# A change to a kernel

A Trainium2 kernel in raw Bass. Each change is traced through the code before it is run; then its result is given, and at the end why.

## The inputs

From the reference program:

~~~python
kernel_name = 'mk_prb_d2_jaxref_r4_d24a75'
~~~

The reference program's inputs, by name, type and shape:

~~~text
L0_attn_x: float32 [2, 2048, 256]
L0_attn_Wq: float32 [256, 256]
L0_attn_bq: float32 [256]
L0_attn_Wk: float32 [256, 256]
L0_attn_bk: float32 [256]
L0_attn_Wv: float32 [256, 256]
L0_attn_bv: float32 [256]
L0_attn_gamma: float32 [256]
L0_attn_beta: float32 [256]
L0_ffn_Wr: float32 [256, 8]
L0_ffn_br: float32 [8]
L0_ffn_W1: float32 [8, 256, 256]
L0_ffn_b1: float32 [8, 256]
L0_ffn_W2: float32 [8, 256, 256]
L0_ffn_b2: float32 [8, 256]
L1_attn_w_qkv: float32 [256, 768]
L1_attn_w_proj: float32 [256, 256]
L1_ffn_router_weight: float32 [16, 256]
L1_ffn_e_bias: float32 [16]
L1_ffn_gate_w: float32 [16, 128, 256]
L1_ffn_up_w: float32 [16, 128, 256]
L1_ffn_down_w: float32 [16, 256, 128]
L1_ffn_sh_gate_w: float32 [256, 256]
L1_ffn_sh_up_w: float32 [256, 256]
L1_ffn_sh_down_w: float32 [256, 256]
~~~

## The kernel

This version passes the check below. Parts that the changes do not touch are left out, as marked.

~~~python
from contextlib import ExitStack
import concourse.bass as bass
from concourse import mybir
P = 128
ALU = mybir.AluOpType
ACT = mybir.ActivationFunctionType
AX = mybir.AxisListType
F32 = mybir.dt.float32
BF16 = mybir.dt.bfloat16
I32 = mybir.dt.int32
U32 = mybir.dt.uint32
class Steps:
# ... lines 13 to 42 left out
def wait(eng, sem, value):
    if not (isinstance(value, int) and value <= 0):
        eng.wait_ge(sem, value)
# ... lines 46 to 50 left out
    for l, (acc, src, out) in each:
        lanes(l, tt, acc, src[:, :, 0:16], src[:, :, 16:32], ALU.add)
    for i in range(2, parts[0][1].shape[2] // 16):
        for l, (acc, src, out) in each:
            lanes(l, tt, acc, acc, src[:, :, 16 * i:16 * i + 16], ALU.add)
    for l, (acc, src, out) in each:
        lanes(l, tt, acc[:, :, 0:4], acc[:, :, 0:4], acc[:, :, 4:8], ALU.add)
    for l, (acc, src, out) in each:
        lanes(l, tt, acc[:, :, 8:12], acc[:, :, 8:12], acc[:, :, 12:16], ALU.add)
    for l, (acc, src, out) in each:
        lanes(l, tt, acc[:, :, 0:4], acc[:, :, 0:4], acc[:, :, 8:12], ALU.add)
    for l, (acc, src, out) in each:
        lanes(l, tt, acc[:, :, 4:6], acc[:, :, 0:4:2], acc[:, :, 1:4:2], ALU.add)
    for l, (acc, src, out) in each:
# ... lines 65 to 103 left out
def first_weights(nc, w, beta, C, E, ctx):
    K = C // P
    sb = lambda name, shape: ctx.enter_context(nc.sbuf_tensor(name, shape, F32))
# ... lines 107 to 112 left out
    def load(eng):
        eng.dma_start(wr[:], w["Wr"].rearrange("(k p) e -> p k e", p=P)).then_inc(w_in, 16)
        eng.dma_start(br[:], w["br"].unsqueeze(0)).then_inc(w_in, 16)
        for dst, name in ((wq, "Wq"), (wk, "Wk"), (wv, "Wv")):
            eng.dma_start(dst[:], w[name].rearrange("(k p) n -> p k n", p=P)).then_inc(w_in, 16)
        for dst, name in ((bq, "bq"), (bk, "bk")):
            eng.dma_start(dst[:], w[name].rearrange("(k p) -> p k", p=P),
                          allow_slow_non_contiguous=True).then_inc(w_in, 16)
        eng.dma_start(bv[:], w["bv"].unsqueeze(0).to_broadcast([P, C])).then_inc(w_in, 16)
        eng.dma_start(bt[:], beta.unsqueeze(0).to_broadcast([P, C])).then_inc(w_in, 16)
    return (wq, wk, wv, bq, bk, bv, bt, wr, br, w_in), load
def norm_and_project(nc, x_dram, xn_dram, mask_dram, kbias_dram, w, shared, load_ahead, x_space, qs_dram, ks_dram, vs_dram, ffn_dram, B, T, C, HEADS,
                     HV, ctx):
    sb = lambda name, shape, dt=F32: ctx.enter_context(nc.sbuf_tensor(name, shape, dt))
    ps = lambda name, shape, dt=F32: ctx.enter_context(nc.psum_tensor(name, shape, dt))
    sem = lambda name: nc.alloc_semaphore(name=name)
    K = C // P
    TT = 4
    CH = TT * P
    NT = B * T // P
    HT = NT // B
    N = B * T // CH
    NB = N // B
    D = C // HEADS
# ... lines 137 to 172 left out
    pq = ps("b_pq", [P, 2, CH])
# ... lines 174 to 199 left out
    with nc.Block() as block:
        @block.sync
        def _(sp):
# ... lines 203 to 209 left out
            def load_experts(b):
                sp.wait_ge(idx_ok, b + 1)
                for s in range(SLOTS):
# ... lines 213 to 218 left out
                    sp.dma_start(b2[:, n], w["b2"][bass.ds(e, 1)].to_broadcast([P, C])).then_inc(exp_in[b], 16)
            def store(c):
                b, u = divmod(c, NB)
                for i in range(4):
                    sp.wait_ge(parts_ok, c * 4 + (i + 1))
                    dst = (qs_dram, ks_dram)[i // 2]
# ... lines 225 to 232 left out
                    for to, src in rows:
                        sp.dma_start(to, src).then_inc(parts_out[i], 16)
# ... lines 235 to 250 left out
            HB = kbias_dram.shape[0] // B
            for b in range(B):
                dst = kbias_dram[b * HB:(b + 1) * HB].rearrange("h (t p) -> t h p", p=P)
                sp.dma_start(dst, kb[b * HT:(b + 1) * HT].unsqueeze(1).to_broadcast([HT, HB, P])).then_inc(stored, 16)
# ... lines 255 to 359 left out
        def _(act):
            def centre(b):
                act.wait_ge(mean_ok, b + 1)
                for t in range(b * HT, b * HT + HT):
                    nc.scalar.activation(c_[:, t, :], x[:, t, :], ACT.Identity, bias=st[:, NM, t:t + 1], scale=1.0).then_inc(centred, 1)
# ... lines 365 to 367 left out
            def quotient(t0):
                for t in (t0, t0 + 1):
                    act.wait_ge(root_ok, t // HT + 1)
                    wait(act, xn_ok, t - 3)
                    nc.scalar.activation(q0[:, t % 4, :], c_[:, t, :], ACT.Copy, scale=st[:, REC, t:t + 1]).then_inc(quot_ok, 1)
            def take_turned(n):
                act.wait_ge(t_ok, n + 1)
                for k in range(K):
                    nc.scalar.copy(xT[:, n % 2, k, :], pT[:, k, :]).then_inc(xT_ok, 1)
            def take(c):
                for i in range(4):
# ... lines 379 to 381 left out
                    nc.scalar.activation(qf[:, i, :], pq[:, i % 2, :], ACT.Relu, bias=bias,
                                         scale=0.25 if i < 2 else 1.0).then_inc(qf_ok, 1)
                    act.wait_ge(qf_ok, c * 4 + (i + 1))
                    wait(act, parts_out[i], c * 64)
                    nc.scalar.copy(parts[:, i, 0, :], qf[:, i, :]).then_inc(hi_ok, 1)
            def hidden(c):
                b = c // NB
                act.wait_ge(exp_in[b], 16 * 4 * SLOTS)
                for i in range(4):
# ... lines 391 to 395 left out
                    nc.scalar.copy(parts[:, i, 1, :], r[:, i, :]).then_inc(mid_ok, 1)
# ... lines 397 to 426 left out
        def _(dve):
# ... lines 428 to 487 left out
            def biased(c):
                wait(dve, va_ok, c * 2)
                for i in range(2):
                    dve.wait_ge(pv_ok, c * 4 + (i + 1))
                    tt(vb[:, i], pv[:, i], bv[:].unsqueeze(1).to_broadcast([P, 2, C]), ALU.add).then_inc(vb_ok, 1)
            def output(c):
# ... lines 494 to 500 left out
                for i in range(2):
                    dve.wait_ge(pv_ok, c * 4 + (2 + i + 1))
                    stt(fo[:, c % 2, 2 * i:2 * i + 2, :], pv[:, i], 0.5,
                        b2h[:, b:b + 1, :].to_broadcast([P, 2, C]), ALU.mult, ALU.add).then_inc(fo_ok, 1)
# ... lines 505 to 539 left out
def attention(nc, qs_dram, ks_dram, vs_dram, kbias_dram, mask_dram, att_dram, slots_dram, x_dram, xn_dram, ffn_dram, gamma, x1_dram,
              ahead_a, ahead_r, B, T, C, HEADS, HV, ctx):
    sb = lambda name, shape, dt=F32: ctx.enter_context(nc.sbuf_tensor(name, shape, dt))
    ps = lambda name, shape, dt=F32: ctx.enter_context(nc.psum_tensor(name, shape, dt))
    sem = lambda name: nc.alloc_semaphore(name=name)
    D = C // HEADS
# ... lines 546 to 549 left out
    KT = T // P
# ... lines 551 to 568 left out
    NG, N1 = len(groups), len(first)
# ... lines 570 to 574 left out
    width = [sum(p[2] for p in g[1]) + 64 for g in groups]
# ... lines 576 to 578 left out
    def plan():
# ... lines 580 to 644 left out
    TT, NCH, NQB = 4, KT // 4, NQ // B
# ... lines 646 to 648 left out
    mean, diff, var, root, one, scale = (sb(f"c_{n}", [P, KT]) for n in ("mean", "diff", "var", "root", "one", "scale"))
# ... lines 650 to 687 left out
    with nc.Block() as block:
        @block.sync
        def _(sp):
# ... lines 691 to 714 left out
            sp.dma_start(G[:], gamma.unsqueeze(0).to_broadcast([P, C])).then_inc(g_in, 16)
# ... lines 716 to 718 left out
            for kind, n, a, hh in steps:
# ... lines 720 to 723 left out
                elif kind == "values" and a == NG - 1 and n + 2 < NQ:
                    sp.wait_ge(values_ok, (n + 1) * NG)
# ... lines 726 to 731 left out
        def _(pool):
# ... lines 733 to 781 left out
            for n in range(NQ):
                pool.wait_ge(values_ok, (n + 1) * NG)
# ... lines 784 to 796 left out
        def _(pe):
# ... lines 798 to 811 left out
            for kind, n, a, hh in steps:
# ... lines 813 to 845 left out
                elif kind == "values":
# ... lines 847 to 851 left out
                    pe.wait_ge(exp_ok, (n * NG + a + 1) * HQ)
                    for kt, q0, qn, at in pieces:
                        for h in range(HQ):
                            mm = nc.tensor.matmul(po[HV * h:HV * h + HV, q0:q0 + qn], vh[:, s, kt, h, :],
                                                  prob[:, a % NP, h, at:at + qn], start=(kt == 0),
                                                  stop=(a in last and kt == pieces[-1][0]),
                                                  tile_position=(0, HV * h))
# ... lines 859 to 866 left out
        def _(act):
            for kind, n, g, hh in steps:
# ... lines 869 to 873 left out
                if hh == 0:
                    wait(act, values_ok, n * NG + g - (NP - 1))
                nc.scalar.activation(prob[:, g % NP, hh, 0:w], pst[:, u % NS, 0:w], ACT.Exp).then_inc(exp_ok, 1)
        @block.vector
        def _(dve):
# ... lines 879 to 885 left out
            def ahead_statistics(src, i):
                for t in (2 * i, 2 * i + 1):
                    ins = nc.vector.bn_stats(stats[:, t, :], src[:, t, :])
# ... lines 889 to 901 left out
            def ahead_scale():
# ... lines 903 to 907 left out
                step_a(nc.vector.reciprocal(scale[:], one[:]))
            def ahead_normalise(src, i):
                for t in (2 * i, 2 * i + 1):
                    ins = ts(A_[:, t, :], src[:, t, :], mean[:, t:t + 1], scale[:, t:t + 1], ALU.subtract, ALU.mult)
                if i == KT // 2 - 1:
                    step_a(ins)
            def ahead_residual(c, i):
                if i == 0:
                    if c == 0:
                        dve.wait_ge(g_in, 16)
                    step_a(tt(ahead_a[:, c], ahead_a[:, c], G[:].unsqueeze(1).to_broadcast([P, TT, C]), ALU.mult))
# ... lines 919 to 921 left out
            H = KT // 2
            def ahead(i):
# ... lines 924 to 927 left out
                elif i == H:
                    ahead_variance(1e-8)
                elif i == H + 1:
                    ahead_scale()
                elif i < 2 * H + 2:
                    ahead_normalise(A_, i - H - 2)
                elif i < 3 * H + 2:
                    ahead_residual(*divmod(i - 2 * H - 2, 2))
                elif i < 4 * H + 2:
                    ahead_statistics(R_, i - 3 * H - 2)
                elif i == 4 * H + 2:
                    ahead_variance(1e-5)
                elif i == 4 * H + 3:
# ... lines 941 to 943 left out
            LAST = max(j for j, s in enumerate(steps) if s[0] in ("first", "max", "rows"))
            tall = [2] * H + [6, 9] + [2] * H
            tall = tall + [4] * H + tall
            after = [j for j, s in enumerate(steps) if s[0] == "score" and j > LAST]
            due = {j: sum(tall) * (i + 1) / (len(after) - 10) for i, j in enumerate(after)}
            slices = used = 0
            for j, (kind, n, a, hh) in enumerate(steps):
# ... lines 951 to 956 left out
                if kind == "first":
# ... lines 958 to 967 left out
                    else:
                        nc.vector.tensor_reduce(mx[:, fh:fh + 2, qt, part], pf[:, slot, :, 0:kn], AX.X, ALU.max).then_inc(max_ok, 1)
                elif kind == "max":
                    of, base = slice(4 * a, 4 * a + 4), (n * NB + a) * 5
                    if hh == 0:
                        dve.wait_ge(max_ok, n * N1 + done_at[a] + 1)
                        nc.vector.tensor_reduce(nm[:, :, of], mx[:, :, of, :], AX.X, ALU.max).then_inc(chain, 1)
# ... lines 975 to 978 left out
                    elif hh == 2:
                        nc.vector.tensor_copy(msp[:, :, 0, :], nm[:, :, of]).then_inc(chain, 1)
                    elif hh == 3:
                        tt(nr[:, :, of], nm[:, :, of], msp[:, :, 0, :], ALU.subtract).then_inc(chain, 1)
                    elif hh == 4:
                        nc.vector.tensor_copy(msp[:, :, 1, :], nr[:, :, of]).then_inc(chain, 1)
                    elif hh == 5:
                        tt(msp[:, :, 2, :], nr[:, :, of], msp[:, :, 1, :], ALU.subtract).then_inc(split_ok, 1)
                elif kind == "rows":
# ... lines 988 to 990 left out
                elif kind == "take":
                    dve.wait_ge(values_ok, n * NG + (last[a] + 1))
                    wait(dve, turn_ok, n * NB + a)
                    nc.vector.tensor_copy(osb[:], po[:]).then_inc(take_ok, 1)
                elif kind == "turn":
# ... lines 996 to 1005 left out
                    dst = att[:, n % 2, a * 4:a * 4 + 4, :].rearrange("p t (h d) -> p t h d", d=D)
                    tt(dst, o[:, :, :, 0:D], rec[:].unsqueeze(3).to_broadcast([P, 4, HQ, D]), ALU.mult).then_inc(att_ok, 1)
            assert slices == len(tall) == 5 * H + 4
def join_and_project(nc, x_dram, xn_dram, att_dram, ffn_dram, gamma, x1_dram, rows_dram, turned_dram, wqkv, router_w, ahead, QT, KT,
                     V1, QL, KL, prob, spare, B, T, C, M, ctx):
    sb = lambda name, shape, dt=F32: ctx.enter_context(nc.sbuf_tensor(name, shape, dt))
    ps = lambda name, shape, dt=F32: ctx.enter_context(nc.psum_tensor(name, shape, dt))
    sem = lambda name: nc.alloc_semaphore(name=name)
    K, TT = C // P, 4
    CH = TT * P
# ... lines 1016 to 1035 left out
    pq = ps("e_pq", [P, 2, CH])
# ... lines 1037 to 1056 left out
    N = B * NCH
# ... lines 1058 to 1064 left out
    with nc.Block() as block:
        @block.sync
        def _(sp):
# ... lines 1068 to 1081 left out
            sp.dma_start(G[:], gamma.unsqueeze(0).to_broadcast([P, C])).then_inc(w_in, 16)
# ... lines 1083 to 1100 left out
        def _(act):
# ... lines 1102 to 1106 left out
            def normalise(i, src, dst, done):
                def body(m):
# ... lines 1109 to 1113 left out
                    for t in range(TT):
                        ins = nc.scalar.activation(dst[:, s, t, :], src[:, s, t, :], ACT.Identity, bias=nb[:, i, s, t:t + 1],
                                                   scale=nq[:, i, s, t:t + 1])
                    ins.then_inc(done, 1)
                return body
            def take(n):
# ... lines 1120 to 1123 left out
                nc.scalar.copy(xs[:, n % 2], pT[:]).then_inc(xs_ok, 1)
            def take_queries(n):
# ... lines 1126 to 1128 left out
                for i in range(2):
                    act.wait_ge(pq_ok, n * 4 + (i + 1))
                    nc.scalar.activation(QT[:, b * K + i, u * CH:(u + 1) * CH], pq[:, i, :], ACT.Copy,
                                         scale=0.25).then_inc(q_ok, 1)
                for i in range(2):
                    act.wait_ge(pq_ok, n * 4 + (2 + i + 1))
                    nc.scalar.copy(KT[:, b * K + i, u * CH:(u + 1) * CH], pq[:, i, :]).then_inc(k_ok, 1)
            def take_values(n):
                b, u = divmod(n, NCH)
                for i in range(2):
                    act.wait_ge(pv_ok, n * 2 + (i + 1))
                    dst = V1[:, b, :, u * TT + 2 * i:u * TT + 2 * i + 2, :].rearrange("p q t e -> p t q e")
                    nc.scalar.copy(dst, pv[:, i].rearrange("p t (q e) -> p t q e", q=NP)).then_inc(v_ok, 1)
# ... lines 1142 to 1155 left out
        def _(pe):
            pe.wait_ge(id_ok, 1)
            def turn(n):
                wait(pe, xs_ok, n)
                if n < NCH:
                    src = ahead[:, n]
                else:
                    pe.wait_ge(y1_ok, n - NCH + 1)
                    src = y1[:, n % 2]
                for k in range(K):
                    for t in range(TT):
                        mm = nc.tensor.transpose(pT[:, k, t * P:(t + 1) * P], src[:, t, k * P:(k + 1) * P], ident[:])
                mm.then_inc(turn_ok, 1)
            def products(n):
# ... lines 1170 to 1173 left out
                for i in range(4):
# ... lines 1175 to 1178 left out
                    for k in range(K):
                        mm = nc.tensor.matmul(pq[:, i % 2, :], w[:, k, i * P:(i + 1) * P], xs[:, s, k, :],
# ... lines 1181 to 1200 left out
            for i in range(2 * K):
                for k in range(K):
                    mm = nc.tensor.matmul(pq[:, 0, i * P:(i + 1) * P], w[:, k, i * P:(i + 1) * P], xl[:, k, :], start=(k == 0),
# ... lines 1204 to 1206 left out
        def _(dve):
# ... lines 1208 to 1210 left out
            def statistics(step, src, i, s, eps):
                for t in range(TT):
                    ins = nc.vector.bn_stats(stats[:, i, t, :], src[:, t, :])
# ... lines 1214 to 1245 left out
            def sum_up(m):
# ... lines 1247 to 1253 left out
                step(tt(o[:, s], o[:, s], G[:].unsqueeze(1).to_broadcast([P, TT, C]), ALU.mult))
# ... lines 1255 to 1262 left out
            def pool_rows(n):
                b, u = divmod(n, NCH)
                dve.wait_ge(xs_ok, n + 1)
                for k in range(K):
                    nc.vector.tensor_reduce(xl[:, k, b * M + u * (CH // L):b * M + (u + 1) * (CH // L)],
                                            xs[:, n % 2, k, :].rearrange("p (l n) -> p l n", n=L), AX.X, ALU.add).then_inc(ls_ok, 1)
            in_turn([(2, NCH, second_norm), (1, NCH, normed_attention), (0, NCH, attended), (1, N, pool_rows), (1, NCH, sum_up)])
            dve.wait_ge(lm_ok, 1)
            for i in range(2 * K):
                dst = (QL, KL)[i // K][:].rearrange("p (b k) m -> p k b m", k=K)[:, i % K]
                ts(dst, pq[:, 0, i * P:(i + 1) * P].rearrange("p (b m) -> p b m", m=M), (0.25, 1.0)[i // K], None,
                   ALU.mult).then_inc(lm_out, 1)
            dve.wait_ge(lm_out, 2 * K)
def landmarks_and_kernel3(nc, QL, KL, KS, KTb, Vb, VTb, qbd, KT, V1, tbd, second_e3t, e_bias, comb, rank, picked, ends, ahead, place, share, GR, TOPG, TOPK, SCALE, T, M, D, NPR, ctx):
    sb = lambda name, shape, dt=F32: ctx.enter_context(nc.sbuf_tensor(name, shape, dt))
    ps = lambda name, shape, dt=F32: ctx.enter_context(nc.psum_tensor(name, shape, dt))
# ... lines 1279 to 1294 left out
    pt = ps("t_pt", [P, 2, 4, P])
    pu = ps("t_pu", [P, P])
    pw = ps("t_pw", [P, 512])
    id0, id_ok, c_ok = sem("t_id0"), sem("t_id_ok"), sem("t_c_ok")
    chain_p = sem("t_chain_p")
    s3_ok, mx_ok, ex_ok, tr_ok, ta_ok, u_ok, uc_ok, w_ok, rs_ok, ts_ok, o_ok, mh_ok = (
        sem(f"t_{n}") for n in ("s3_ok", "mx_ok", "ex_ok", "tr_ok", "ta_ok", "u_ok", "uc_ok", "w_ok",
# ... lines 1302 to 1320 left out
    pairs_of = lambda i: pt[:, i].rearrange("p a b -> p (a b)")
# ... lines 1322 to 1327 left out
    d2 = sb("l_d2", [P, NPR, M])
    e2 = sb("l_e2", [P, NPR, M])
    kb = sb("l_kb", [P, NPR, P])
    mx, sm, cm = (sb(f"l_{n}", [P, NPR]) for n in ("mx", "sm", "cm"))
# ... lines 1332 to 1334 left out
    marks = pt[:].rearrange("p a b c -> p (a b c)").rearrange("p (n m) -> p n m", m=M)
    turned_marks = pt[:].rearrange("p a b c -> p (a b) c")
    HALF = NPR // 2
    DEPTH = 4
    with nc.Block() as block:
        @block.sync
        def _(sp):
            sp.dma_start(eb[:], e_bias.unsqueeze(0).to_broadcast([P, E])).then_inc(r_in, 16)
        @block.gpsimd
        def _(pool):
# ... lines 1345 to 1375 left out
            nc.gpsimd.tensor_tensor(VTb[:], e2[:], over(cm[:], M), ALU.mult)
            pool.wait_ge(kt_ok, 4)
            nc.gpsimd.tensor_tensor(Vb[:], KTb[:], over(cm[:], M), ALU.mult)
        @block.tensor
        def _(pe):
            def mark_products(n, bm, r):
                if n == 0:
                    pe.wait_ge(q_ok, BM)
                    pe.wait_ge(ks_ok, 1)
                    for a in range(NPR):
# ... lines 1386 to 1421 left out
            def turn(n, bm, r):
# ... lines 1423 to 1425 left out
                elif n == 1:
                    pe.wait_ge(cm_ok, 1)
                elif n in (2, 3):
                    pe.wait_ge(kt_ok, 2 * (n - 1))
                elif n == COUNT:
                    pe.wait_ge(taken, 1)
                turn_half(n, 0, r)
            def turn_half(n, half, r):
                wait(pe, ex_ok, n * 2 + (half + 1))
                for i in (2 * half, 2 * half + 1):
                    wait(pe, ta_ok, n * 4 + (i - 1))
                    for t in range(4):
                        k = i * 4 + t
                        mm = nc.tensor.transpose(pt[:, i % 2, t, :], e3[:, r % 2, k * P:(k + 1) * P], ident[:])
# ... lines 1440 to 1442 left out
            def values(n, bm, r):
                wait(pe, ta_ok, n * 4 + 4)
                wait(pe, uc_ok, n)
                for k in range(NT):
                    g = k % 4
                    mm = nc.tensor.matmul(pu[32 * g:32 * g + 32, :], V1[:, n, k, :], e3t[r % 2][k // (NT // 2)][:, k % (NT // 2), :], start=(k < 4),
                                          stop=(k >= NT - 4), tile_position=(0, 32 * g))
                mm.then_inc(u_ok, 1)
            def gather(n, bm, r):
# ... lines 1452 to 1455 left out
                nc.tensor.matmul(pw[:, 0:32], ttb[:], sel[:], start=True, stop=True).then_inc(w_ok, 1)
            staggered(pe, NPR, DEPTH, [(2, mark_sums), (2, mark_turn), (2, counts), (1, scores), (1, mark_products), (4, gather), (2, turn), (3, values), (2, turn_rest)], 4)
        @block.scalar
        def _(act):
            def take_turned(n, bm, r):
                wait(act, u_ok, n - 1)
                for i in (0, 1):
                    wait(act, tr_ok, n * 4 + (i + 1))
                    nc.scalar.copy(e3t[r % 2][0][:, i * 4:i * 4 + 4, :], pt[:, i % 2]).then_inc(ta_ok, 1)
            def take_rest(n, bm, r):
                for i in (2, 3):
                    wait(act, tr_ok, n * 4 + (i + 1))
                    nc.scalar.copy(e3t[r % 2][1][:, (i - 2) * 4:(i - 2) * 4 + 4, :], pt[:, i % 2]).then_inc(ta_ok, 1)
# ... lines 1469 to 1480 left out
            def place_marks(n, bm, r):
                if n == 1:
                    act.wait_ge(k2_ok, 1)
                    act.wait_ge(ones_ok, 1)
                    nc.scalar.copy(kb[0:M, :, 0:M], e2[0:M]).then_inc(bd_ok, 1)
                    nc.scalar.copy(kb[M:P, :, M:P], e2[M:P]).then_inc(bd_ok, 1)
            def take_marks(n, bm, r):
                if n in (2, 3):
                    act.wait_ge(lt_ok, n - 1)
                    part = slice((n - 2) * HALF, (n - 1) * HALF)
                    nc.scalar.copy(KTb[0:M, part], turned_marks[0:M, :, 0:M]).then_inc(kt_ok, 1)
                    nc.scalar.copy(KTb[M:P, part], turned_marks[M:P, :, M:P]).then_inc(kt_ok, 1)
            staggered(act, NPR, DEPTH, [(2, take_marks), (2, take_turned), (1, exp), (1, exp_marks), (1, place_marks), (2, take_rest)], 4)
        @block.vector
        def _(dve):
# ... lines 1496 to 1500 left out
            for bm in range(BM):
                tt(qbd[:, bm * 4:bm * 4 + 4, :].rearrange("p a (b m) -> p (a b) m", m=M),
                   qs[:, bm:bm + 1, :].to_broadcast([P, H8, M]), over(hm[:], M), ALU.mult).then_inc(q_ok, 1)
# ... lines 1504 to 1510 left out
            def group_scores():
                dve.wait_ge(r_in, 16)
                both(tt, sc[:], comb[:], eb[:].unsqueeze(1).to_broadcast([P, NR, E]), ALU.add)
                pairs = [(i, j) for i in range(EG) for j in range(i + 1, EG)]
                best = [tmp[:, l, :, 0:GR] for l in range(2)]
                for n, (i, j) in enumerate(pairs):
# ... lines 1517 to 1525 left out
            def count(val, n, items):
                for i0 in items:
                    for after in (True, False):
                        part = []
                        for l, i in enumerate((i0, i0 + 1)):
# ... lines 1531 to 1533 left out
                        for l, i, cols in part:
                            me = val[:, :, i:i + 1].to_broadcast([P, NR, cols.stop - cols.start])
# ... lines 1536 to 1541 left out
            def choose_groups():
# ... lines 1543 to 1545 left out
                both(tt, groups, groups, rank[:, 1, :, 0:GR].unsqueeze(3).to_broadcast([P, NR, GR, EG]), ALU.mult)
# ... lines 1547 to 1551 left out
            def weights():
                both(tt, comb[:], comb[:], rank[:, 1], ALU.mult)
                both(nc.vector.tensor_reduce, s1[:], comb[:], AX.X, ALU.add)
# ... lines 1555 to 1575 left out
            def count_tiles():
                both(tt, total[:], until[:, :, NR - 1:NR].to_broadcast([P, E, NR]),
                     steps_[:].unsqueeze(1).to_broadcast([P, E, NR]), ALU.is_gt)
                both(nc.vector.tensor_reduce, full[:], total[:], AX.X, ALU.add)
# ... lines 1580 to 1583 left out
            def of_choice(dst, val, k):
                both(nc.vector.scalar_tensor_tensor, by[:], rank[:, 0], float(k), val, ALU.is_equal, ALU.mult)
                both(nc.vector.tensor_reduce, dst, by[:], AX.X, ALU.add)
# ... lines 1587 to 1589 left out
            def route(n, bm, r):
                if n == 0:
                    group_scores()
                elif n == 1:
                    choose_groups()
                elif n < 2 + E // 2:
                    count(sc[:], E, [2 * (n - 2)])
                elif n == 2 + E // 2:
                    pick()
                elif n == 3 + E // 2:
                    weights()
                elif n == COUNT:
                    count_ahead()
                elif n == COUNT + 1:
                    count_tiles()
                elif n == COUNT + 2:
                    find_places(0)
                elif n == COUNT + 3:
                    of_choice(share[:, 0], comb[:], 0)
                    lanes.join(0)
            def shift_marks(n, bm, r):
                if n == 0:
                    dve.wait_ge(s2_ok, 1)
                    mark_step(nc.vector.tensor_reduce(mx[:], marks, AX.X, ALU.max))
                    tt(d2[:], marks, over(mx[:], M), ALU.subtract).then_inc(d_ok, 1)
            def normalise_marks(n, bm, r):
                if n == 0:
                    dve.wait_ge(e_ok, 1)
                    mark_step(nc.vector.tensor_reduce(sm[:], e2[:], AX.X, ALU.add))
                    mark_step(nc.vector.reciprocal(sm[:], sm[:]))
                    tt(e2[:], e2[:], over(sm[:], M), ALU.mult).then_inc(k2_ok, 1)
                elif n == 1:
                    dve.wait_ge(cs_ok, 1)
                    mark_step(nc.vector.tensor_reduce(cm[:], marks, AX.X, ALU.max))
                    nc.vector.reciprocal(cm[:], cm[:]).then_inc(cm_ok, 1)
            def maximum(n, bm, r):
                s = r % 2
                for h in range(2):
                    wait(dve, s3_ok, n * 2 + (h + 1))
                    nc.vector.tensor_reduce(nmh[:, s, h:h + 1], p3[:, h * HT:(h + 1) * HT], AX.X, ALU.max,
# ... lines 1630 to 1633 left out
            def take_values(n, bm, r):
                wait(dve, u_ok, n + 1)
                wait(dve, w_ok, n)
                nc.vector.tensor_copy(ttb[:], pu[:]).then_inc(uc_ok, 1)
            def divide(n, bm, r):
# ... lines 1639 to 1646 left out
                wait(dve, w_ok, n + 1)
                nc.vector.tensor_scalar(tsc[:], pw[:, 0:32], rs[:, s:s + 1], None, ALU.mult).then_inc(ts_ok, 1)
                wait(dve, ts_ok, n + 1)
                dst = tbd[:, bass.ds(n, 1), :][:, 0]
                nc.vector.tensor_tensor(dst.rearrange("p (h d) -> p h d", h=2), tsc[:].rearrange("p (h d) -> p h d", h=2),
                                        over(bmask[:], 16), ALU.mult).then_inc(o_ok, 1)
            staggered(dve, NPR, DEPTH, [(2, take_counts), (2, normalise_marks), (1, maximum), (1, shift_marks), (4, divide), (3, take_values), (2, route)], 4)
def scatter(nc, dst, index, src):
    return nc.gpsimd.indirect_dma_start(out=dst, out_offset=bass.IndirectOffsetOnAxis(ap=index.bitcast(U32), axis=0), in_=src,
                                        in_offset=None)
def inverse(nc, KTb, Vb, VTb, tbd, W, comb, rank, ends, ahead, place, share, owner, rows_dram, xrows, slots_dram, early, TOPK, NPR, ITERS,
            ctx):
    sb = lambda name, shape, dt=F32: ctx.enter_context(nc.sbuf_tensor(name, shape, dt))
    ps = lambda name, shape, dt=F32: ctx.enter_context(nc.psum_tensor(name, shape, dt))
# ... lines 1661 to 1668 stand in the diff
    NT = owner.shape[1]
    C = xrows.shape[2] - 16
    chain = sem("r_chain2")
    tiles_i = sb("r_tiles_i", [1, NT], I32)
    tiles_f = sb("r_tiles_f", [1, NT])
    by = sb("r_by2", [P, NR, E])
    placef = sb("r_placef2", [P, NR])
    before = sb("r_before", [1, NT, E])
    ownerf = sb("r_ownerf", [1, NT])
    consts, share_ok, tag_ok, sent = (sem(f"r_{n}") for n in ("consts2", "share_ok", "tag_ok", "sent"))
# ... lines 1679 to 1684 stand in the diff
    with nc.Block() as block:
        @block.sync
        def _(sp):
            for i, part in enumerate((slice(0, NR // 4), slice(NR // 4, NR))):
                sp.dma_start(xrows[:, part, 0:C], rows_dram.rearrange("(n p) c -> p n c", p=P)[:, part]).then_inc(rows_in[i], 16)
        @block.gpsimd
        def _(pool):
            nc.gpsimd.memset(eye[:], 0.0).then_inc(id0, 1)
            for h in range(2):
                pool.wait_ge(id0, h + 1)
# ... lines 1695 to 1701 stand in the diff
            nc.gpsimd.tensor_copy(tiles_f[:], tiles_i[:]).then_inc(consts, 1)
            nc.gpsimd.memset(xrows[:, :, C:], 0.0).then_inc(tag_ok, 1)
            pool.wait_ge(tag_ok, 1)
            for k in range(-(-early // NR)):
                if k:
                    pool.wait_ge(sent, 16 * k * NR)
                nc.gpsimd.iota(xrows[:].bitcast(I32)[:, :, C:C + 1], pattern=[[P * TOPK, NR], [1, 1]], base=k,
                               channel_multiplier=TOPK).then_inc(tag_ok, 1)
                wait(pool, share_ok, k)
                nc.gpsimd.tensor_copy(xrows[:, :, C + 1:C + 2], share[:, k].unsqueeze(2)).then_inc(tag_ok, 1)
                pool.wait_ge(tag_ok, 2 * k + 3)
                for t in range(min(NR, early - k * NR)):
                    if k == 0 and t in (0, NR // 4):
                        pool.wait_ge(rows_in[t // (NR // 4)], 16)
                    scatter(nc, slots_dram, place[:, k, t:t + 1], xrows[:, t, :]).then_inc(sent, 16)
# ... lines 1717 to 1762 stand in the diff
            lanes = Lanes(dve, chain, 2)
            tt, ts = nc.vector.tensor_tensor, nc.vector.tensor_scalar
            def both(operation, *operands):
                lanes.join(1)
                lanes(0, operation, *operands)
                lanes.last[1] = lanes.last[0]
            def of_choice(dst, val, k):
                both(nc.vector.scalar_tensor_tensor, by[:], rank[:, 0], float(k), val, ALU.is_equal, ALU.mult)
                both(nc.vector.tensor_reduce, dst, by[:], AX.X, ALU.add)
            def find_place_and_share(k):
                of_choice(placef[:], ahead[:].rearrange("p e t -> p t e"), k)
                both(nc.vector.tensor_copy, place[:, k], placef[:])
                of_choice(share[:, k], comb[:], k)
                lanes.join(0)
                dve.sem_inc(share_ok, 1)
            def compare_owners():
                dve.wait_ge(consts, 1)
                both(tt, before[:], ends[0:1, :].unsqueeze(1).to_broadcast([1, NT, E]), over(tiles_f[:], E), ALU.is_le)
            def find_owners():
                both(nc.vector.tensor_reduce, ownerf[:], before[:], AX.X, ALU.add)
# ... lines 1783 to 1803 stand in the diff
    sem = lambda name: nc.alloc_semaphore(name=name)
    assert B == 2
    K = C // P
    H8, H = P // D, C // D
    NT = T // P
    N, DEPTH = B * NT, 8
    hm = sb("k_hm", [P, H8])
    kbd = sb("k_kbd", [P, B * K, H8, M])
    ident = sb("k_ident", [P, P])
    wp = sb("k_wp", [P, K, C])
    d = sb("k_d", [P, 2, H, M])
    e = sb("k_e", [P, 2, H, M])
# ... lines 1816 to 1821 left out
    pt = ps("k_pt", [P, H // 2, P])
# ... lines 1823 to 1827 left out
    TOPK, NR = place.shape[1], place.shape[2]
# ... lines 1829 to 1832 left out
    with nc.Block() as block:
# ... lines 1834 to 1868 left out
        def _(pe):
# ... lines 1870 to 1872 left out
            def scores(n, u, s):
                wait(pe, d_ok, n - 1)
                for k in range(K):
                    for g in range(2):
                        half = slice(g * P // 2, (g + 1) * P // 2)
                        mm = nc.tensor.matmul(p1[:, s, g * H8 + k * H8 // 2:g * H8 + (k + 1) * H8 // 2, :],
                                              QT[half, s * K + k, u * P:(u + 1) * P],
                                              kbd[half, s * K + k, g * H8 // 2:(g + 1) * H8 // 2, :],
                                              start=True, stop=True, tile_position=(g * P // 2, 0))
                mm.then_inc(s_ok, 1)
            def turn(n, u, s):
                wait(pe, n_ok, n + 1)
                wait(pe, ta_ok, n)
                for i in range(H // 2):
                    mm = nc.tensor.transpose(pt[:, i, :], en[:, s, 2 * i:2 * i + 2, :].rearrange("p h m -> p (h m)"), ident[:])
                mm.then_inc(t_ok, 1)
            def values(n, u, s):
                wait(pe, ta_ok, n + 1)
                wait(pe, va_ok, n)
                for k in range(K):
                    for g in range(4):
                        mm = nc.tensor.matmul(pv[32 * g:32 * g + 32, k, :], W[:, s * (H // 2) + k * 4 + g, :],
                                              et[:, s, g // 2 * 4 + k * 2 + g % 2, :],
                                              start=True, stop=True, tile_position=(0, 32 * g))
# ... lines 1897 to 1905 left out
        def _(act):
            def take_turned(n, u, s):
                wait(act, t_ok, n + 1)
                wait(act, v_ok, n - 1)
                nc.scalar.copy(et[:, s], pt[:]).then_inc(ta_ok, 1)
# ... lines 1911 to 1914 left out
            def take_values(n, u, s):
                wait(act, v_ok, n + 1)
                wait(act, o_ok, n - 1)
                nc.scalar.copy(svt[:, s], pv[:]).then_inc(va_ok, 1)
            staggered(act, N, DEPTH, [(5, take_turned), (2, exp), (5, take_values)])
        @block.vector
        def _(dve):
            dve.wait_ge(hm_ok, 1)
            for bk in range(B * K):
                ins = nc.vector.tensor_tensor(kbd[:, bk], KS[:, bk:bk + 1, :].to_broadcast([P, H8, M]), over(hm[:], M), ALU.mult)
            ins.then_inc(kbd_ok, 1)
            def shift(n, u, s):
                wait(dve, s_ok, n + 1)
                nc.vector.tensor_reduce(mx[:, s], p1[:, s], AX.X, ALU.max).then_inc(max_ok, 1)
# ... lines 1929 to 1931 left out
            def sums(n, u, s):
                wait(dve, e_ok, n + 1)
                nc.vector.tensor_reduce(sm[:, s], e[:, s], AX.X, ALU.add).then_inc(sum_ok, 1)
# ... lines 1935 to 1945 left out
    sb = lambda name, shape: ctx.enter_context(nc.sbuf_tensor(name, shape, F32))
# ... lines 1947 to 1956 left out
def experts(nc, turned_dram, gu, d, w_in, owner, y4_space, x2, slots_dram, parts_dram, out_dram, N, C, I, E, NSH,
            TOPK, ctx):
    sb = lambda name, shape, dt=F32: ctx.enter_context(nc.sbuf_tensor(name, shape, dt))
    sem = lambda name: nc.alloc_semaphore(name=name)
    K, CH, TT = C // P, 512, 4
# ... lines 1962 to 1979 left out
    ps = ctx.enter_context(nc.psum_tensor("x_ps", [P, 8, CH], F32))
    pg = ps[:, 0:4].rearrange("p (s i) n -> p s i n", i=2)
    py = ps[:, 4:8].rearrange("p (s b) (t c) -> p s (b t) c", s=2, c=C)
# ... lines 1983 to 1998 left out
    TH = TT // 2
# ... lines 2000 to 2005 left out
    with nc.Block() as block:
        @block.sync
        def _(sp):
# ... lines 2009 to 2017 left out
            for c in range(NCH):
                src = parts_dram[0:N * TOPK].rearrange("(n p k) c -> p n (k c)", p=P, k=TOPK)
                if c >= 2:
                    sp.wait_ge(summed, TOPK * (c - 1))
                sp.dma_start(y4[:, c % 2], src[:, c * TT:(c + 1) * TT, :]).then_inc(y4_in[c % 2], 16)
# ... lines 2023 to 2107 left out
        def _(act):
            for n in range(NU + 1):
                if n < NU:
# ... lines 2111 to 2113 left out
                    nc.scalar.copy(xs[:, n % 2], pT[:, n % 2]).then_inc(xs_ok, 1)
# ... lines 2115 to 2120 left out
            def store(c):
                for h in range(2) if c == NCH - 1 else (None,):
                    act.wait_ge(o_ok, 2 * c + (2 if h is None else h + 1))
                    t0, t1 = (c * TT, (c + 1) * TT) if h is None else (c * TT + h * TH, c * TT + (h + 1) * TH)
                    for k in range(K):
                        act.dma_start(tiled(out_dram)[:, t0:t1, k * P:(k + 1) * P], result(c, h)[:, :, k, :]).then_inc(out_ok, 16)
# ... lines 2127 to 2138 left out
        def _(dve):
            tt = nc.vector.tensor_tensor
            for n in range(1, NU + 3):
# ... lines 2142 to 2154 left out
                if 0 <= m < NU:
# ... lines 2156 to 2159 left out
                    tt(yr[:, m % YB], pyr[:, m % 2], tags[:, 2 * m:2 * m + 2, 1:2].to_broadcast([P, 2, C]), ALU.mult).then_inc(yr_ok, 1)
# ... lines 2161 to 2187 left out
def two_layers(nc, x, Wq, bq, Wk, bk, Wv, bv, gamma, beta, Wr, br, W1, b1, W2, b2, w_qkv, w_proj, router_wT, e_bias,
               gate_w, up_w, down_w, sh_gate_w, sh_up_w, sh_down_w, out):
    B, T, C = x.shape
    N = B * T
    HEADS, HV = 16, 32
    DA = C // HEADS
    NQ = B * HEADS // 4
    NPR = B * HEADS // 2
    M, ITERS = 64, 6
    E, GROUPS, TOP_GROUPS, TOP_K, SCALE = 16, 4, 2, 4, 2.5
    I = gate_w.shape[2]
# ... lines 2199 to 2218 left out
    with ExitStack() as kept:
# ... lines 2220 to 2230 left out
        with nc.cleanup_on_exit():
            with ExitStack() as layer:
# ... lines 2233 to 2236 left out
                with ExitStack() as lm:
                    sb = lambda name, shape: lm.enter_context(nc.sbuf_tensor(name, shape, F32))
                    KS = sb("KS", [P, B * C // P, M])
                    W = sb("W", [P, NPR, 32])
                    xrows = sb("x_rows", [P, N // P, XW])
                    KT = xrows[:].rearrange("p n c -> p (n c)")[:, 0:B * C // P * T].rearrange("p (a t) -> p a t", t=T)
                    with ExitStack() as k23:
                        s2 = lambda name, shape: k23.enter_context(nc.sbuf_tensor(name, shape, F32))
# ... lines 2245 to 2249 left out
                        tbd = s2("tbd", [P, NPR, 32])
                        k2T, inv, invT = (s2(n, [P, NPR, P]) for n in ("k2T", "inv", "invT"))
                        unused = [a[:].rearrange("p n c -> p (n c)")[:, NPR * M:].rearrange("p (t c) -> p t c", c=P) for a in (k2T, inv)]
                        stacked = [a[:].rearrange("p n c -> p (n c)")[:, 0:NPR * M].rearrange("p (n m) -> p n m", m=M) for a in (k2T, inv, invT)]
                        with ExitStack() as kv:
                            s3 = lambda name, shape: kv.enter_context(nc.sbuf_tensor(name, shape, F32))
                            V1 = s3("V1", [P, B, NPR // B, T // P, 32])
                            QL, KL = (s3(n, [P, B * C // P, M]) for n in ("QL", "KL"))
                            qbd = s3("qbd", [P, NPR, P])
# ... lines 2259 to 2261 left out
                            with ExitStack() as c:
                                landmarks_and_kernel3(nc, QL, KL, KS, *stacked, qbd, KT, V1[:].rearrange("p b q t e -> p (b q) t e"), tbd, unused, e_bias, comb, rank, picked, ends, slots_ahead, place, share, GROUPS,
                                        TOP_GROUPS, TOP_K, SCALE, T, M, DA, NPR, c)
                        with ExitStack() as c:
                            inverse(nc, *stacked, tbd, W, comb, rank, ends, slots_ahead, place, share, owner, rows_dram, xrows, slots, EARLY, TOP_K, NPR, ITERS, c)
                    gu, d, w_in, load = expert_weights(nc, gate_w, up_w, down_w, sh_gate_w, sh_up_w, sh_down_w, C, I, E, NSH, lm)
                    with ExitStack() as c:
                        kernel1(nc, QT, KS, W, w_proj, x1, load, place, share, xrows, slots, EARLY, B, T, C, M, DA, c)
# ... lines 2270 to 2282 left out
    I = a['L1_ffn_gate_w'].shape[1]
# ... lines 2284 to 2300 left out
~~~

## The check

Each version is built for the chip and then run in the instruction-level simulator with its race detector on. The run must end, and the outputs must be finite and agree with the reference within bounds. A version can fail by a data race, a semaphore race, a deadlock, NaN or inf, wrong values, a read of memory that it has not written, or a refusal by the build. The simulator fills memory that was never written with NaN and refuses most reads of bytes that still belong to an earlier tile.

## Change 1, to the kernel above

~~~diff
--- before.py
+++ after.py
@@ -1661,8 +1661,10 @@
     sem = lambda name: nc.alloc_semaphore(name=name)
     NG, M = NPR // 4, VTb.shape[2]
     two = [slice(h * M, (h + 1) * M) for h in range(2)]
-    At, X = (sb(f"i_{n}", [P, NPR, M]) for n in ("At", "X"))
-    B3 = sb("i_B3", [P, NPR, M])
+    AQ = sb("i_AQ", [P, NPR, 2, M])
+    X = sb("i_X", [P, NPR, M])
+    t0, t1 = (sb(f"i_t{i}", [P, NPR, 32]) for i in range(2))
+    LAST = ITERS - 1
     eye = sb("i_eye", [P, M])
     eyes = sb("i_eyes", [P, 3, M])
     NR, E = comb.shape[1], comb.shape[2]
@@ -1679,6 +1681,8 @@
     chain_p = sem("r_chain_p")
     pm = ps("i_pm", [P, 2 * NG, 4 * P])
     pq = pm[:, :, 0:4 * M].rearrange("p b (k m) -> p b k m", m=M)
+    pw = pm[:, :, 0:4 * 2 * M].rearrange("p b (k m) -> p b k m", m=2 * M)
+    pt = pm[:, :, 0:4 * 32].rearrange("p b (k m) -> p b k m", m=32)
     id0, eye_ok, mm_ok, dv_ok, ac_ok, w_ok = (
         sem(f"i_{n}") for n in ("id0", "eye_ok", "mm_ok", "dv_ok", "ac_ok", "w_ok"))
     rows_in = [sem(f"r_rows_in{i}") for i in range(2)]
@@ -1695,7 +1699,7 @@
                 nc.gpsimd.affine_select(out=eye[:], in_=eye[:], compare_op=ALU.not_equal, fill=1.0, base=-h * M,
                                         pattern=[[-1, M]], channel_multiplier=1).then_inc(id0, 1)
             pool.wait_ge(id0, 3)
-            for i, v in enumerate((7.0, 15.0, 13.0)):
+            for i, v in enumerate((7.0, 15.0, 3.25)):
                 nc.gpsimd.tensor_scalar(eyes[:, i, :], eye[:], v, None, ALU.mult).then_inc(eye_ok, 1)
             step = Steps(pool, chain_p)
             step(nc.gpsimd.iota(tiles_i[:], pattern=[[1, NT]], base=0, channel_multiplier=0))
@@ -1717,46 +1721,62 @@
             pool.wait_ge(sent, 16 * early)
         @block.tensor
         def _(pe):
-            def iteration(it):
-                plan = ((KTb, Vb), (Vb, KTb), (At, X), (At, X), (VTb, B3), (B3, VTb))
-                for i, (lhs, rhs) in enumerate(plan):
-                    for g in range(NG):
-                        dv = {0: 0, 1: 0, 2: 1, 3: 2, 4: 3, 5: 3}[i]
-                        ac = {0: 0, 1: 0, 2: 1, 3: 1, 4: 1, 5: 1}[i]
-                        if dv == 0:
-                            wait(pe, dv_ok, it * (3 * NG))
-                            wait(pe, ac_ok, it * (3 * NG))
-                        else:
-                            pe.wait_ge(dv_ok, it * (3 * NG) + ((dv - 1) * NG + g + 1))
-                            pe.wait_ge(ac_ok, it * (3 * NG) + ((ac - 1) * NG + g + 1))
-                        if i == 5:
-                            pe.wait_ge(dv_ok, it * (3 * NG) + (2 * NG + g + 1))
-                        for k in range(4):
-                            n = g * 4 + k
-                            for h in two:
-                                mm = nc.tensor.matmul(pq[h, (i % 2) * NG + g, k, :], lhs[h, n, :], rhs[h, n, :],
-                                                      start=True, stop=True, tile_position=(h.start, h.start))
-                        mm.then_inc(mm_ok, 1)
+            def product(s, out, width, lhs, rhs, g):
+                for k in range(4):
+                    n = g * 4 + k
+                    for h in two:
+                        mm = nc.tensor.matmul(out[h, s % 2 * NG + g, k, 0:width], lhs(h, n), rhs(h, n), start=True, stop=True,
+                                              tile_position=(h.start, h.start))
+                mm.then_inc(mm_ok, 1)
+            A = lambda h, n: AQ[h, n, 0, :]
+            Q = lambda h, n: AQ[h, n, 1, :]
+            both_AQ = lambda h, n: AQ[h, n].rearrange("p a m -> p (a m)")
+            x = lambda h, n: X[h, n, :]
+            for g in range(NG):
+                product(0, pq, M, lambda h, n: KTb[h, n, :], lambda h, n: Vb[h, n, :], g)
             for it in range(ITERS):
-                iteration(it)
-            pe.wait_ge(ac_ok, ITERS * 3 * NG)
-            pe.wait_ge(dv_ok, ITERS * 3 * NG)
-            for n in range(NPR):
-                for h in two:
-                    mm = nc.tensor.matmul(pm[h, 0, n * 32:(n + 1) * 32], VTb[h, n, :], tbd[h, n, :], start=True, stop=True,
-                                          tile_position=(h.start, h.start))
-            mm.then_inc(w_ok, 1)
+                s = 1 + 3 * it
+                for g in range(NG):
+                    pe.wait_ge(ac_ok, it * NG + g + 1)
+                    pe.wait_ge(dv_ok, (3 * it) * NG + g + 1)
+                    product(s, pq, M, A, x, g)
+                for g in range(NG):
+                    pe.wait_ge(dv_ok, (3 * it + 1) * NG + g + 1)
+                    product(s + 1, pq, M, A, x, g)
+                for g in range(NG):
+                    pe.wait_ge(dv_ok, (3 * it + 2) * NG + g + 1)
+                    if it == 0:
+                        product(s + 2, pq, M, Q, A, g)
+                    elif it < LAST:
+                        product(s + 2, pw, 2 * M, x, both_AQ, g)
+                    else:
+                        product(s + 2, pt, 32, x, lambda h, n: tbd[h, n, :], g)
+            for g in range(NG):
+                pe.wait_ge(ac_ok, ITERS * NG + g + 1)
+                product(s + 3, pt, 32, Q, lambda h, n: t0[h, n, :], g)
+            for g in range(NG):
+                pe.wait_ge(dv_ok, (3 * LAST + 3) * NG + g + 1)
+                product(s + 4, pt, 32, lambda h, n: VTb[h, n, :], lambda h, n: t1[h, n, :], g)
         @block.scalar
         def _(act):
+            quad = lambda a, g: a[:, g * 4:g * 4 + 4, :]
+            for g in range(NG):
+                act.wait_ge(mm_ok, g + 1)
+                nc.scalar.copy(AQ[:, g * 4:g * 4 + 4, 0, :], pq[:, g]).then_inc(ac_ok, 1)
             for it in range(ITERS):
-                for i, dst, scale in ((1, At, 1.0), (4, Vb, 0.25), (5, VTb, 0.25)):
-                    for g in range(NG):
-                        act.wait_ge(mm_ok, it * (6 * NG) + (i * NG + g + 1))
-                        nc.scalar.activation(dst[:, g * 4:g * 4 + 4, :], pq[:, (i % 2) * NG + g], ACT.Copy,
-                                             scale=scale).then_inc(ac_ok, 1)
-            act.wait_ge(w_ok, 1)
-            nc.scalar.copy(W[:].rearrange("p n e -> p (n e)"), pm[:, 0]).then_inc(ac_ok, 1)
-            act.wait_ge(ac_ok, ITERS * 3 * NG + 1)
+                s = 3 + 3 * it
+                for g in range(NG):
+                    act.wait_ge(mm_ok, s * NG + g + 1)
+                    if it == 0:
+                        nc.scalar.copy(AQ[:, g * 4:g * 4 + 4, 0, :], pq[:, s % 2 * NG + g]).then_inc(ac_ok, 1)
+                    elif it < LAST:
+                        nc.scalar.copy(quad(AQ[:].rearrange("p n a m -> p n (a m)"), g), pw[:, s % 2 * NG + g]).then_inc(ac_ok, 1)
+                    else:
+                        nc.scalar.copy(quad(t0, g), pt[:, s % 2 * NG + g]).then_inc(ac_ok, 1)
+            for g in range(NG):
+                act.wait_ge(mm_ok, (s + 2) * NG + g + 1)
+                nc.scalar.copy(quad(W, g), pt[:, (s + 2) % 2 * NG + g]).then_inc(ac_ok, 1)
+            act.wait_ge(ac_ok, (ITERS + 2) * NG)
         @block.vector
         def _(dve):
             dve.wait_ge(eye_ok, 3)
@@ -1783,21 +1803,33 @@
                 both(ts, ownerf[:], ownerf[:], float(E - 1), None, ALU.min)
                 both(nc.vector.tensor_copy, owner[:], ownerf[:])
                 lanes.join(0)
-            def polynomial(it, i, dst, e):
+            def polynomial(s, dst, e, scale):
                 for g in range(NG):
-                    dve.wait_ge(mm_ok, it * (6 * NG) + (i * NG + g + 1))
-                    nc.vector.scalar_tensor_tensor(dst[:, g * 4:g * 4 + 4, :], pq[:, (i % 2) * NG + g], -1.0,
+                    dve.wait_ge(mm_ok, s * NG + g + 1)
+                    nc.vector.scalar_tensor_tensor(dst[:, g * 4:g * 4 + 4, :], pq[:, s % 2 * NG + g], scale,
                                                    eyes[:, e:e + 1, :].to_broadcast([P, 4, M]), ALU.mult,
                                                    ALU.add).then_inc(dv_ok, 1)
+            def complement(it):
+                for g in range(NG):
+                    dve.wait_ge(ac_ok, it * NG + g + 1)
+                    nc.vector.scalar_tensor_tensor(X[:, g * 4:g * 4 + 4, :], AQ[:, g * 4:g * 4 + 4, 0, :], -1.0,
+                                                   eyes[:, 0:1, :].to_broadcast([P, 4, M]), ALU.mult, ALU.add).then_inc(dv_ok, 1)
+            complement(0)
             for it in range(ITERS):
-                for i, dst, e in ((0, X, 0), (2, X, 1), (3, B3, 2)):
-                    polynomial(it, i, dst, e)
+                s = 1 + 3 * it
+                polynomial(s, X, 1, -1.0)
+                polynomial(s + 1, AQ[:, :, 1, :] if it == 0 else X, 2, -0.25)
+                if it < LAST:
+                    complement(it + 1)
                 if it + 1 < TOPK:
                     find_place_and_share(it + 1)
                 elif it + 1 == TOPK:
                     compare_owners()
                 elif it == TOPK:
                     find_owners()
+            for g in range(NG):
+                dve.wait_ge(mm_ok, (s + 3) * NG + g + 1)
+                nc.vector.tensor_copy(t1[:, g * 4:g * 4 + 4, :], pt[:, (s + 3) % 2 * NG + g]).then_inc(dv_ok, 1)
 def kernel1(nc, QT, KS, W, wproj, x1_dram, load_ahead, place, share, xrows, slots_dram, early, B, T, C, M, D, ctx):
     sb = lambda name, shape, dt=F32: ctx.enter_context(nc.sbuf_tensor(name, shape, dt))
     ps = lambda name, shape, dt=F32: ctx.enter_context(nc.psum_tensor(name, shape, dt))
~~~

### Trace

1. Diff in order.
- Buffers: `At` and `B3` go. `AQ` [P,NPR,2,M], `t0` and `t1` [P,NPR,32], and `LAST`=5 arrive, and `X` stays.
- Views: `pw` (width 128) and `pt` (width 32) over `pm`.
- Pool: the third eye constant goes from 13.0 to 3.25.
- PE: new `product` sequence, with `mm_ok` counted as 4 per product. The `w_ok` increment goes.
- ACT: copies into `AQ`, `t0` and `W`, with a new `ac_ok` count.
- DVE: `complement`, `polynomial` with a scale, a final `t1` copy, and a new `dv_ok` count.

2. Sizes. HEADS=16 and B=2 give NPR=16, so NG=4 and M=64. `pm` is [128,8,512] fp32, which is all 8 banks, as before. `pw` takes 4*128=512 columns, exactly one bank. `pt` takes 128. Each matmul stays in bank `s % 2 * NG + g`. `both_AQ` merges adjacent dims into 128 contiguous columns. The output `pw[h, bank, k, 0:128]` matches, on 64 partitions at 0 or 64, with tile positions (0,0) and (64,64). The two row tiles write different quadrants, so they do not meet in a bank × quadrant.

3. Space. The old three buffers took 12 KiB per partition. The new ones take 8+4+2+2=16, so +4 KiB. The full total cannot be formed. However, the `kv` stack is closed before `inverse`, and with it go `qbd` (8 KiB), `V1`, `QL`, `KL` and the landmark buffers `d2`, `e2` and `kb` (16 KiB). That earlier stage sat on the same outer allocations, so the growth is small beside what was freed.

4. `mm_ok` numbering. Product s, group g completes at 4s+g+1. PE issues s=0, then it=0: 1,2,3; it=1: 4,5,6; it=5: 16,17,18; then `s + 3`=19 and `s + 4`=20 with s=16. ACT uses `s = 3 + 3 * it`, so 3..18, and afterwards s=18 makes `(s + 2)`=20. DVE ends with s=16 and reads 19. All three engines agree, and so do the bank parities: 19 in banks 4-7, 20 in banks 0-3.

5. `ac_ok`. The initial copies give 1..4, it=0 gives 5..8, it=5 gives 25..28, and `W` gives 29..32. PE waits `it * NG + g + 1`: it=0 is the initial copy, it=1 is 5..8. Before product 19 it waits 24+g+1, the `t0` copy. The final wait is (6+2)*4=32, which is reached exactly.

6. `dv_ok`. `complement(0)` gives 1..4, polynomial(1) 5..8, polynomial(2) 9..12, `complement(1)` 13..16. At it=5, complement(5) ended at 64, polynomial(16) is 65..68, polynomial(17) 69..72 and `t1` 73..76. PE waits 3it*4, (3it+1)*4, (3it+2)*4 and last 18*4+g+1=73.., each the intended producer.

7. Is there a cycle? DVE blocks in `complement(1)` on `ac_ok` 5, which needs product 3, which needs `dv_ok` 9, issued earlier on DVE. PE's product 4 needs `dv_ok` 13 and `ac_ok` 5. Every wait points back. The routing work sits after `complement(it + 1)` and waits only on its own lanes and `consts`. With TOPK=4 it still runs places at it=0..2, `compare_owners` at it=3 and `find_owners` at it=4.

8. Can a PSUM bank be overwritten early? Bank g:
- Product 0 is read by ACT. Product 2 waits `dv_ok` 5+g, whose polynomial waited for product 1, which waited `ac_ok` g+1.
- Product 3 into bank 4+g waits `dv_ok` 9+g, after polynomial(1) read it.
- Product 4 into bank g waits `dv_ok` 13+g, after polynomial(2).
- Product 5 into bank 4+g follows product 4's wait on `ac_ok` 5+g, the read of product 3.
- Product 19 in bank 4+g waits for the `t0` copy, which follows product 18 and so polynomial(17).
- Product 20 in bank g waits for `t1`; the `t0` read of product 18 was already awaited by product 19.

No engine touches a bank while PE writes it.

9. SBUF hazards. `X` group g:
- `polynomial(s, X)` waits for product s, its last reader.
- For it≥1, `polynomial(s + 1, X)` waits for product s+1.
- `complement(it + 1)` waits `ac_ok`, whose ACT copy waited for product s+2, the last reader of `X`.

ACT rewrites `AQ` group g after product s+2 of that group. Earlier PE reads finished first, since the Trainium skill (TensorE) states that matmuls complete in program order. DVE's read of `AQ[..., 0, :]` in complement precedes its `dv_ok`, which product s awaited, so that read is also ahead of ACT's next write. DVE's Q write at it=0 is awaited by product 3, and ACT first rewrites slot 1 at it=1, after product 6.

10. First reads. Could slot 1 of `AQ` be read unwritten? It is first read as `Q` in product 3, after polynomial(2) filled every group. `both_AQ` starts at it=1. `t0` and `t1` are written group by group, each of the four groups before its own read. `W` is filled by four quads of [P,4,32], all 16 n. `tbd`, `VTb`, `KTb` and `Vb` come from the earlier block.

11. Algebra. Out = lhs.T @ rhs. The old loop had V←V·0.25(13I−A(15I−A(7I−A))), A=KV. The new A0=KTb.T·Vb=K·V0. `A` is now used as lhs, giving A.T X, so symmetry is required. `Vb` is `KTb` times `cm` and `VTb` is `e2` times `cm`. For those two to be mutual transposes, as the old loop needed, `cm` must be one scalar per head, so A0=c·K·K.T is symmetric. Later A are polynomials in A0.
- Q=3.25I−0.25·A·X2 matches eye 3.25 and scale −0.25; eyes 0 and 1 stay at 7 and 15.
- Product 3: QA=A1. Later, Q_it·[A|Qacc].
- it=5: t0=Q5·tbd; 19: Qacc·t0; 20: V0·t1.

The result is V0·Q0…Q5·tbd, six steps as before. The factors commute.

12. Rounding: A is no longer recomputed from K·V, and transposes are taken as symmetric. How do errors grow? With eigenvalues near 1 and near 0, an antisymmetric error s goes to about s and 1.5s in the cross entries, 0.5s between ones, and 3.25s between small ones, where Q itself is 3.25. Accumulated Q is at most 3.25^6≈1180, so fp32 noise is about 1e-4 absolute. That should fit ordinary bounds, but the bound is unseen.

13. Operands. The ACT copies read fp32 PSUM and write SBUF. `scalar_tensor_tensor` takes one PSUM tensor at most; complement takes two SBUF tensors, both starting at partition 0. `w_ok` is allocated without use, and no wait on it remains.

14. Weighing. No fault was found in counts, banks, buffers or algebra. The riskiest new access is `complement(it + 1)` overwriting `X` while PE may read it; `dve.wait_ge(ac_ok, it * NG + g + 1)` closes that through ACT's `mm_ok` wait. The remaining doubt is numerical drift. The forecast is a pass.

Verdict before the run: it passes the check (chance of passing: 88 in 100).

### Result

The version passed the check. It also gave the right result on a Trainium2 chip.

## Why change 1 passed

A near version failed with a data race:

~~~text
PsumBankConflict: PSUM bank conflict (core 0): DVE READ(i_pm) and the earlier Activation READ(i_pm) both use PSUM bank 0, partitions 0-31, and nothing orders them: the earlier instruction is Activation instruction #1587 and engine DVE is only synchronized with Activation instructions through #1586.
Prior Instruction I-19428 : ACT TensorCopy wait:S[i_mm_ok]>=1 out=[dt.float32@i_AQ_set:[[2048, 128], [128, 4], [1, 64]]] in=[dt.float32@i_pm_set:[[4096, 128], [1, 256]]]  update:S[i_ac_ok]++1
[cut]
~~~

From that version to this one:

~~~diff
--- before.py
+++ after.py
@@ -1804,17 +1804,22 @@
                 both(nc.vector.tensor_copy, owner[:], ownerf[:])
                 lanes.join(0)
-            def polynomial(s, src, dst, e, scale):
+            def polynomial(s, dst, e, scale):
                 for g in range(NG):
                     dve.wait_ge(mm_ok, s * NG + g + 1)
-                    nc.vector.scalar_tensor_tensor(dst[:, g * 4:g * 4 + 4, :], src[:, s % 2 * NG + g, :, 0:M], scale,
+                    nc.vector.scalar_tensor_tensor(dst[:, g * 4:g * 4 + 4, :], pq[:, s % 2 * NG + g], scale,
                                                    eyes[:, e:e + 1, :].to_broadcast([P, 4, M]), ALU.mult,
                                                    ALU.add).then_inc(dv_ok, 1)
-            polynomial(0, pq, X, 0, -1.0)
+            def complement(it):
+                for g in range(NG):
+                    dve.wait_ge(ac_ok, it * NG + g + 1)
+                    nc.vector.scalar_tensor_tensor(X[:, g * 4:g * 4 + 4, :], AQ[:, g * 4:g * 4 + 4, 0, :], -1.0,
+                                                   eyes[:, 0:1, :].to_broadcast([P, 4, M]), ALU.mult, ALU.add).then_inc(dv_ok, 1)
+            complement(0)
             for it in range(ITERS):
                 s = 1 + 3 * it
-                polynomial(s, pq, X, 1, -1.0)
-                polynomial(s + 1, pq, AQ[:, :, 1, :] if it == 0 else X, 2, -0.25)
+                polynomial(s, X, 1, -1.0)
+                polynomial(s + 1, AQ[:, :, 1, :] if it == 0 else X, 2, -0.25)
                 if it < LAST:
-                    polynomial(s + 2, pw if it else pq, X, 0, -1.0)
+                    complement(it + 1)
                 if it + 1 < TOPK:
                     find_place_and_share(it + 1)
~~~

The easiest place to break was the PSUM product that becomes `A`. ACT copies it from `pq[:, g]` into `AQ` after `mm_ok` reaches `g + 1`, and DVE needs the same values for `7I - A`.

The near version let DVE take them from PSUM with `polynomial(0, pq, X, 0, -1.0)`, whose wait was the same `mm_ok` value. Both readers were released by PE and nothing ordered them. The message names ACT's copy (`S[i_mm_ok]>=1`) and a DVE read of `i_pm`, bank 0, partitions 0-31. That DVE read is very likely `polynomial(0, ...)` at g = 0. `polynomial(s + 2, pw if it else pq, ...)` had the same shape against ACT's later copies; the message does not report it.

Here `complement` waits `ac_ok` at `it * NG + g + 1` and reads `AQ[:, g * 4:g * 4 + 4, 0, :]` in SBUF. Each product then has one PSUM reader: ACT for 0, 3, 6, ..., 18 and 20, DVE for the others. PE's next write to a bank is ordered behind that reader.

The deciding rule is in the message and in the Trainium skill's PSUM page: two engines may not use one bank and quadrant unordered, two reads included. That page measured the ScalarE and VectorE read pair raising the collision error on trn2. The near version on a chip is not run.

The trace in hindsight. The forecast was right. Two details are loose, and neither changes the outcome. Step 9 calls product s+2 the last reader of `X`, but at it=0 product 3 reads only `AQ`, and the last reader of `X` is product 2, which comes earlier on PE. Step 10 has `polynomial(2)` fill every group before product 3 first reads slot 1, but the waits go group by group: group g of product 3 waits only for its own group. Steps 4 to 6 carried it; the recount gives `mm_ok` 84 in all, `ac_ok` 32 and `dv_ok` 76, with every wait on its intended producer. Step 8 asked only whether PE overwrites a bank early and never asked whether ACT and DVE read one bank together, which is what the near version got wrong. Step 14 chose the right line, `dve.wait_ge(ac_ok, it * NG + g + 1)`, but for the overwrite of `X`, not for the bank. The result settles the doubts of steps 3 and 12: the space fits, and the drift from assumed symmetry stays within the check's bounds, which are not printed. Step 3 leaned on allocations partly left out.

To carry over. When a change gives a PSUM result a second consumer on another engine, check that the two reads of that bank and quadrant are ordered with each other, not merely both behind the matmul; reading the first consumer's SBUF copy behind its semaphore does this.
